# A change to a kernel

A Trainium2 kernel in Tile. Each change is traced through the code before it is run; then its result is given, and at the end why.

## The reference

~~~python
import numpy as np
import jax
import jax.numpy as jnp
def _softmax(x, axis=-1):
    return jax.nn.softmax(x, axis=axis)
def _gelu(x):
    return jax.nn.gelu(x, approximate=True)
def _silu(x):
    return jax.nn.silu(x)
def _sigmoid(x):
    return jax.nn.sigmoid(x)
def _layernorm(x, axis=-1, eps=1e-05):
    m = jnp.mean(x, axis=axis, keepdims=True)
    v = jnp.var(x, axis=axis, keepdims=True)
    return (x - m) / jnp.sqrt(v + eps)
def _scatter_add(tgt, idx, src, axis=0):
    return tgt.at[idx].add(src)
def _segment_sum(src, seg, n):
    return jax.ops.segment_sum(src, seg, n)
kernel_name = 'mk_seq_preln_d1_jaxref_r4_c6da50'
def setup_inputs(seed: int=0):
    np.random.seed(seed)
    _w = jnp.asarray
    def _L0_attn_setup():
        import jax, jax.numpy as jnp
        import numpy as np
        B, T, D = (4, 1024, 256)
        HD = 64
        H = D // HD
        C = 64
        key = jax.random.key(seed)
        k1, k2, k3 = jax.random.split(key, 3)
        out = jax.random.normal(k1, (B, T, D), jnp.float32)
        W_write = jax.random.normal(k2, (D, D), jnp.float32) * 0.03
        W_read = jax.random.normal(k3, (D, D), jnp.float32) * 0.03
        decay = jnp.full((H,), 4.6, jnp.float32)
        log_alpha = jnp.log(jnp.full((H,), 0.03, jnp.float32))
        return {'out': out, 'W_write': W_write, 'W_read': W_read, 'decay': decay, 'log_alpha': log_alpha}
    _L0_attn_in = _L0_attn_setup()
    def _L0_ffn_setup():
        import jax, jax.numpy as jnp
        import numpy as np
        NUM_EXPERTS = 8
        TOP_K = 2
        key = jax.random.key(seed)
        ks = jax.random.split(key, 6)
        B, S, D, F = (2, 512, 256, 1024)
        E = NUM_EXPERTS
        sd = 1.0 / np.sqrt(D)
        sf = 1.0 / np.sqrt(F)
        return {'x': jax.random.normal(ks[0], (B, S, D), dtype=jnp.float32), 'gate_w': jax.random.normal(ks[1], (E, D), dtype=jnp.float32) * sd, 'w1': jax.random.uniform(ks[2], (F, E, D), dtype=jnp.float32, minval=-sd, maxval=sd), 'b1': jax.random.uniform(ks[3], (E, F), dtype=jnp.float32, minval=-sd, maxval=sd), 'w2': jax.random.uniform(ks[4], (D, E, F), dtype=jnp.float32, minval=-sf, maxval=sf), 'b2': jax.random.uniform(ks[5], (E, D), dtype=jnp.float32, minval=-sf, maxval=sf)}
    _L0_ffn_in = _L0_ffn_setup()
    _d = {'L0_attn_out': _L0_attn_in['out'], 'L0_attn_W_write': _L0_attn_in['W_write'], 'L0_attn_W_read': _L0_attn_in['W_read'], 'L0_attn_decay': _L0_attn_in['decay'], 'L0_attn_log_alpha': _L0_attn_in['log_alpha'], 'L0_ffn_gate_w': _L0_ffn_in['gate_w'], 'L0_ffn_w1': _L0_ffn_in['w1'], 'L0_ffn_b1': _L0_ffn_in['b1'], 'L0_ffn_w2': _L0_ffn_in['w2'], 'L0_ffn_b2': _L0_ffn_in['b2']}
    _x0 = _d['L0_attn_out']
    _d['L0_attn_out'] = jax.random.normal(jax.random.fold_in(jax.random.key(seed), 1), (2, 2048, 256), dtype=_x0.dtype)
    del _x0
    return _d
def reference(L0_attn_out, L0_attn_W_write, L0_attn_W_read, L0_attn_decay, L0_attn_log_alpha, L0_ffn_gate_w, L0_ffn_w1, L0_ffn_b1, L0_ffn_w2, L0_ffn_b2):
    def _L0_attn_ref(out, W_write, W_read, decay, log_alpha):
        import jax, jax.numpy as jnp
        import numpy as np
        B, T, D = (4, 1024, 256)
        HD = 64
        H = D // HD
        C = 64
        Bb, Tt, Dd = out.shape
        d, Hh, Cc = (HD, D // HD, C)
        out32 = out.astype(jnp.float32)
        gamma = jax.nn.sigmoid(decay)
        log_gamma = jnp.log(gamma)
        v = (out32 @ W_write.T).reshape(Bb, Tt, Hh, d).transpose(0, 2, 1, 3)
        rk = out32.reshape(Bb, Tt, Hh, d).transpose(0, 2, 1, 3)
        wk = jnp.pad(rk[:, :, :-1], ((0, 0), (0, 0), (1, 0), (0, 0)))
        BH = Bb * Hh
        gamma_bh = jnp.tile(gamma, Bb)
        log_gamma_bh = jnp.tile(log_gamma, Bb)
        nC = Tt // Cc
        v_ch = v.reshape(BH, nC, Cc, d).transpose(1, 0, 2, 3)
        rk_ch = rk.reshape(BH, nC, Cc, d).transpose(1, 0, 2, 3)
        wk_ch = wk.reshape(BH, nC, Cc, d).transpose(1, 0, 2, 3)
        p = jnp.arange(Cc)
        diffs = jnp.clip(p[:, None] - 1 - p[None, :], 0)
        causal = p[:, None] > p[None, :]
        M = jnp.exp(diffs[None].astype(jnp.float32) * log_gamma_bh[:, None, None]) * causal[None]
        g_p = gamma_bh[:, None] ** p[None, :].astype(jnp.float32)
        g_w = gamma_bh[:, None] ** (Cc - 1 - p)[None, :].astype(jnp.float32)
        g_C = gamma_bh ** Cc
        def scan_fn(W, chunk):
            rk_c, wk_c, v_c = chunk
            inter = jnp.einsum('bij,bcj->bci', W, rk_c) * g_p[:, :, None]
            S = jnp.einsum('bcd,bkd->bck', rk_c, wk_c)
            intra = jnp.einsum('bck,bkd->bcd', S * M, v_c)
            W_new = g_C[:, None, None] * W + jnp.einsum('bci,bcj->bij', v_c * g_w[:, :, None], wk_c)
            return (W_new, inter + intra)
        W0 = jnp.zeros((BH, d, d), jnp.float32)
        _, reads = jax.lax.scan(scan_fn, W0, (rk_ch, wk_ch, v_ch))
        reads = reads.transpose(1, 0, 2, 3).reshape(Bb, Hh, Tt, d)
        alpha = jnp.exp(log_alpha)[None, :, None, None]
        reads = (alpha * reads).transpose(0, 2, 1, 3).reshape(Bb, Tt, Dd)
        return out + (reads @ W_read.T).astype(out.dtype)
    def _L0_ffn_ref(x, gate_w, w1, b1, w2, b2):
        import jax, jax.numpy as jnp
        import numpy as np
        NUM_EXPERTS = 8
        TOP_K = 2
        logits = jnp.einsum('bsd,ed->bse', x, gate_w)
        probs = jax.nn.softmax(logits, axis=-1)
        topk_probs, topk_idx = jax.lax.top_k(probs, TOP_K)
        oh = jax.nn.one_hot(topk_idx, NUM_EXPERTS, dtype=x.dtype)
        h = jnp.einsum('bsd,fed,bske->bskf', x, w1, oh)
        h = h + jnp.take(b1, topk_idx, axis=0)
        h = jax.nn.gelu(h)
        y = jnp.einsum('bskf,def,bske->bskd', h, w2, oh)
        y = y + jnp.take(b2, topk_idx, axis=0)
        out = jnp.sum(y * topk_probs[..., None], axis=-2)
        return out
    x = L0_attn_out
    x = x + _L0_attn_ref(_layernorm(x, axis=-1), L0_attn_W_write, L0_attn_W_read, L0_attn_decay, L0_attn_log_alpha)
    x = x + _L0_ffn_ref(_layernorm(x, axis=-1), L0_ffn_gate_w, L0_ffn_w1, L0_ffn_b1, L0_ffn_w2, L0_ffn_b2)
    return x
_drawn_inputs = setup_inputs
def setup_inputs(seed=0):
    import zlib
    import numpy as np
    out = dict(_drawn_inputs(seed))
    spreads = {'L0_attn_decay': (4.599999904632568, 0.2), 'L0_attn_log_alpha': (-3.5065579414367676, 0.2)}
    factors = {'L0_ffn_b1': 8.0, 'L0_ffn_b2': 8.0}
    for name, (base, spread) in spreads.items():
        noise = np.random.default_rng([zlib.crc32(name.encode()), seed]).standard_normal(out[name].shape)
        drawn = base * np.exp(spread * noise) if base else spread * noise
        out[name] = jnp.asarray(drawn.astype(out[name].dtype))
    for name, factor in factors.items():
        out[name] = (out[name] * factor).astype(out[name].dtype)
    return out
~~~

## The kernel

This version passes the check below.

~~~python
from contextlib import ExitStack
import concourse.bass as bass
import concourse.tile as tile
from concourse import mybir
from concourse.ap import dram_disjoint_views
from concourse.bass import IndirectOffsetOnAxis, ds
from concourse.masks import make_identity
from concourse._compat import with_exitstack
F32 = mybir.dt.float32
I32 = mybir.dt.int32
AF = mybir.ActivationFunctionType
ALU = mybir.AluOpType
AX = mybir.AxisListType
PSUM = bass.MemoryType.PSUM
ENG = mybir.EngineType
P = 128
B, T, D = 2, 2048, 256
H, HD = 4, 64
E, F = 8, 1024
N = B * T
NC = T // P
G = 4
NG = N // (G * P)
FC = F // P
SB = 128
RB = N + SB
ROW = D + E + 1
DUMMY = E * RB
EPS = 1e-5
def full_by(q):
    return max(0, -(-(2 * G * P * (q + 1) - E * (SB - 1)) // SB))
EARLY = [full_by(q) - (full_by(q - 1) if q else 0) for q in range(NG - 1)]
NMAX = (2 * N + E * (SB - 1)) // SB - sum(EARLY)
NTILE = sum(EARLY) + NMAX
@with_exitstack
def block_kernel(
    ctx: ExitStack,
    tc: tile.TileContext,
    x: bass.AP,
    wwT: bass.AP,
    wrT: bass.AP,
    wr: bass.AP,
    decay: bass.AP,
    log_alpha: bass.AP,
    gateT: bass.AP,
    w1: bass.AP,
    b1: bass.AP,
    w2: bass.AP,
    b2: bass.AP,
    out: bass.AP,
    slots: bass.AP,
):
    nc = tc.nc
    keep = ctx.enter_context(tc.tile_pool(name="keep", bufs=1))
    grp = ctx.enter_context(tc.tile_pool(name="grp", bufs=2))
    chk = ctx.enter_context(tc.tile_pool(name="chk", bufs=2))
    sml = ctx.enter_context(tc.tile_pool(name="sml", bufs=2))
    tok = ctx.enter_context(tc.tile_pool(name="tok", bufs=3))
    ps_t = ctx.enter_context(tc.tile_pool(name="ps_t", bufs=1, space=PSUM))
    ps_m = ctx.enter_context(tc.tile_pool(name="ps_m", bufs=3, space=PSUM))
    ps_s = ctx.enter_context(tc.tile_pool(name="ps_s", bufs=1, space=PSUM))
    ps_y = ctx.enter_context(tc.tile_pool(name="ps_y", bufs=2, space=PSUM))
    def one(shape, dt, name):
        return keep.tile(shape, dt, name=name)
    w2_sb = one([P, E, FC * D], F32, "w2_sb")
    b1_sb = one([P, E, FC], F32, "b1_sb")
    def load_x(p):
        xin = chk.tile([P, B, D], F32, tag="xin", name=f"xin_{p}", bufs=3)
        nc.sync.dma_start(xin, x.rearrange("b t d -> t b d")[p * P : (p + 1) * P])
        return xin
    ctx.enter_context(tc.manual_schedule(engines={ENG.PE, ENG.DVE, ENG.Activation, ENG.Pool, ENG.SP}))
    wwg = one([P, 2, D + E], F32, "wwg")
    wrg = one([P, 2, D + E], F32, "wrg")
    dec = one([P, 6], F32, "dec")
    lal = one([P, 2], F32, "lal")
    wr_sb = one([P, 2, D], F32, "wr_sb")
    xins = {0: load_x(0)}
    nc.scalar.dma_start(dec, decay)
    nc.scalar.dma_start(lal, log_alpha)
    nc.sync.dma_start(wwg[:, :, :D], wwT.rearrange("(c p) o -> p c o", p=P))
    nc.scalar.dma_start(wwg[:, :, D:], gateT.rearrange("(c p) e -> p c e", p=P))
    xins[1] = load_x(1)
    nc.scalar.dma_start(wrg[:, :, :D], wrT.rearrange("(c p) o -> p c o", p=P))
    nc.scalar.dma_start(wr_sb, wr.rearrange("(c p) o -> p c o", p=P))
    def iota(t, pattern, base, step):
        nc.gpsimd.iota(t, pattern, base=base, channel_multiplier=step, allow_small_or_imprecise_dtypes=True)
        return t
    ident = one([P, P], F32, "ident")
    make_identity(nc, ident)
    expo = one([P, G], F32, "expo")
    nc.gpsimd.memset(expo, -0.5)
    age = iota(one([P, P], F32, "age"), [[1, P]], -1, -1)
    pos = iota(one([P, P], F32, "pos"), [[1, P]], 0, 0)
    left = iota(one([P, 1], F32, "left"), [[0, 1]], P - 1, -1)
    neg = one([P, 6], F32, "neg")
    nc.vector.tensor_scalar(neg, dec, -1.0, None, ALU.mult)
    mag = one([P, 6], F32, "mag")
    nc.vector.tensor_tensor(mag, dec, neg, ALU.max)
    lg = one([P, 6], F32, "lg")
    nc.scalar.activation(lg, mag, AF.Exp, scale=-1.0)
    alpha = one([P, 2], F32, "alpha")
    nc.scalar.activation(alpha, lal, AF.Exp)
    nc.vector.tensor_scalar(neg, neg, 0.0, None, ALU.max)
    nc.vector.tensor_scalar(age, age, 0.0, None, ALU.max)
    def decays():
        nc.vector.tensor_scalar(lg, lg, 1.0, None, ALU.add)
        nc.scalar.activation(lg, lg, AF.Ln)
        yield
        nc.vector.tensor_tensor(lg, lg, neg, ALU.add)
        nc.vector.tensor_scalar(lg, lg, -1.0, None, ALU.mult)
        nc.vector.tensor_scalar(g_w, lg[:, 0:H], left, None, ALU.mult)
        for h in range(H):
            nc.scalar.activation(dmask[:, h % 2, h // 2, :], age, AF.Exp, scale=lg[:, h : h + 1])
        dmask4 = dmask.rearrange("p j g c -> p (j g) c")
        nc.gpsimd.affine_select(
            out=dmask4, in_=dmask4, pattern=[[0, H], [1, P]], compare_op=ALU.is_gt,
            fill=0.0, base=0, channel_multiplier=-1,
        )
        nc.scalar.activation(g_w, g_w, AF.Exp)
        nc.scalar.activation(g_c, lg[:, 4:6], AF.Exp, scale=float(P))
        for hh in range(2):
            nc.scalar.activation(g_p[:, hh, :], pos, AF.Exp, scale=lg[:, 4 + hh : 5 + hh])
        yield
    dmask = one([P, 2, 2, P], F32, "dmask")
    g_p = one([P, 2, P], F32, "g_p")
    g_w = one([P, H], F32, "g_w")
    g_c = one([P, 2], F32, "g_c")
    ones = one([P, P], F32, "ones")
    before = one([P, P], F32, "before")
    state = one([P, B, 2, HD], F32, "state")
    pcol = one([P, 1], F32, "pcol")
    empty = one([P, ROW], F32, "empty")
    ebase, e_of, rank_e = one([P, E], F32, "ebase"), one([P, E], F32, "e_of"), one([P, E], F32, "rank_e")
    carry, taken = one([P, E], F32, "carry"), one([P, E], F32, "taken")
    jj = one([P, NMAX], F32, "jj")
    token = one([P, NC, B], F32, "token")
    base_e = one([P, G, E], F32, "base_e")
    def setup_rest():
        nc.gpsimd.memset(ones, 1.0)
        nc.gpsimd.memset(state, 0.0)
        iota(pcol, [[0, 1]], 0, 1)
        nc.gpsimd.memset(empty, 0.0)
        nc.gpsimd.tensor_scalar(empty[:, ROW - 1 : ROW], pcol, float(N), None, ALU.add)
        nc.scalar.dma_start(slots[DUMMY : DUMMY + SB, :], empty)
        nc.scalar.dma_start(out[N : N + SB, :], empty[:, :D])
        nc.gpsimd.memset(before, 1.0)
        nc.gpsimd.affine_select(
            out=before, in_=before, pattern=[[1, P]], compare_op=ALU.is_gt,
            fill=0.0, base=0, channel_multiplier=-1,
        )
        iota(ebase, [[RB, E]], 0, 0)
        iota(e_of, [[1, E]], 0, 0)
        iota(rank_e, [[-1, E]], E, 0)
        nc.gpsimd.tensor_copy(carry, ebase)
        nc.gpsimd.tensor_copy(taken, ebase)
        iota(jj, [[1, NMAX]], 0, 0)
        iota(token, [[P, NC], [T, B]], 0, 1)
        nc.gpsimd.memset(base_e, 2.718281828459045)
        nc.scalar.dma_start(b1_sb, b1)
    slot_views = iter(dram_disjoint_views(slots, 2 * N // P + E + NTILE))
    out_views = iter(dram_disjoint_views(out, NC + NTILE))
    def behind(ins, names):
        for name in names:
            tc.add_manual_dep(
                ins.ins, name, mybir.DependencyInfo(mybir.DependencyClass.Sync, mybir.DependencyReason.DATA),
                reason="rows in DRAM",
            )
        names.clear()
    def wide(t, k):
        return t.unsqueeze(2).to_broadcast([P, t.shape[1], k])
    def by_e(t, n):
        return t.unsqueeze(1).to_broadcast([P, n, t.shape[1]])
    def rstd_of(var, n, name):
        ve = sml.tile([P, n], F32, tag=f"ve{n}", name=f"ve_{name}")
        nc.vector.tensor_scalar(ve, var, EPS, None, ALU.add)
        r = sml.tile([P, n], F32, tag=f"rstd{n}", name=f"rstd_{name}")
        nc.gpsimd.tensor_tensor(r, ve, expo[:, :n], ALU.pow)
        return ve, r
    def shift_of(mean, r, n, name):
        nm = sml.tile([P, n], F32, tag=f"shift{n}", name=f"shift_{name}")
        nc.vector.scalar_tensor_tensor(nm, mean, -1.0, r, ALU.mult, ALU.mult)
        return nm
    gsum = one([P, E], F32, "gsum")
    ys, wks, yTs, x1s, ups, stats2, rgs, wkgs = {}, {}, {}, {}, {}, {}, {}, {}
    shifts, decayed, vs, rdTs = {}, {}, {}, {}
    EASY = 6
    mark = {}
    landing = []
    def group_tiles(q):
        if q not in x1s:
            x1s[q] = grp.tile([P, G, D + E], F32, tag="x1", name=f"x1_{q}")
            stats2[q] = grp.tile([P, G, 2], F32, tag="mv2", name=f"mv2_{q}")
        return x1s[q], stats2[q]
    def norm_stats(p):
        xin = xins[p]
        st = sml.tile([P, B, 6], F32, tag="st", name=f"st_{p}")
        mv = sml.tile([P, B, 2], F32, tag="mv", name=f"mv_{p}", bufs=3)
        for b in range(B):
            nc.vector.bn_stats(st[:, b, :], xin[:, b, :])
            nc.vector.bn_aggr(mv[:, b, :], st[:, b, :])
        ups[p] = (mv, *rstd_of(mv[:, :, 1], B, f"a{p}"))
    def norm(p):
        xin = xins[p]
        mv, ve, rstd = ups[p]
        shift = shift_of(mv[:, :, 0], rstd, B, f"a{p}")
        y = chk.tile([P, B, D], F32, tag="y", name=f"y_{p}", bufs=3)
        for b in range(B):
            if 0 < p < EASY:
                nc.scalar.activation(
                    y[:, b, :], xin[:, b, :], AF.Identity, bias=shift[:, b : b + 1], scale=rstd[:, b : b + 1]
                )
            else:
                nc.vector.tensor_scalar(
                    y[:, b, :], xin[:, b, :], rstd[:, b : b + 1], shift[:, b : b + 1], ALU.mult, ALU.add
                )
        wk = chk.tile([P, B, D], F32, tag="wk", name=f"wk_{p}")
        if p == 0:
            nc.gpsimd.memset(wk[0:1, :, :], 0.0)
        else:
            nc.sync.dma_start(wk[0:1, :, :], ys[p - 1][127:128, :, :])
        nc.sync.dma_start(wk[1:113, :, :], y[0:112, :, :])
        nc.sync.dma_start(wk[113:128, :, :], y[112:127, :, :])
        ys[p], wks[p] = y, wk
        if p + 2 < NC:
            xins[p + 2] = load_x(p + 2)
        up = sml.tile([P, B], F32, tag="up", name=f"up_{p}")
        nc.vector.tensor_scalar(up, rstd, 1.0, None, ALU.add)
        shifts[p] = (shift, up)
    def sums(p):
        q, at = p // 2, 2 * (p % 2)
        xin, (shift, up) = xins.pop(p), shifts.pop(p)
        x1, _ = group_tiles(q)
        for b in range(B):
            nc.scalar.activation(
                x1[:, at + b, :D], xin[:, b, :], AF.Identity, bias=shift[:, b : b + 1], scale=up[:, b : b + 1]
            )
    def gate_parts(p):
        mv, ve, rstd = ups[p]
        std1 = sml.tile([P, B], F32, tag="std1", name=f"std1_{p}", bufs=3)
        nc.vector.tensor_tensor(std1, ve, rstd, ALU.mult)
        nc.vector.tensor_scalar(std1, std1, 1.0, None, ALU.add)
        mg = sml.tile([P, B, E], F32, tag="mg", name=f"mg_{p}", bufs=3)
        nc.vector.tensor_tensor(mg, wide(mv[:, :, 0], E), by_e(gsum, B), ALU.mult)
        ups[p] = (std1, mg)
    def transposes(p):
        yT = chk.tile([P, B, 2, P + 1], F32, tag="yT", name=f"yT_{p}")
        pt = ps_t.tile([P, B, 2, P], F32, tag="pt", name=f"pt_{p}")
        for b in range(B):
            for c in range(2):
                nc.tensor.transpose(pt[:, b, c, :], ys[p][:, b, c * P : (c + 1) * P], ident)
        if p == 0:
            nc.gpsimd.memset(yT[:, :, :, 0:1], 0.0)
            nc.vector.tensor_copy(yT[:, :, :, 1:], pt)
        else:
            nc.scalar.copy(yT[:, :, :, 0:1], yTs[p - 1][:, :, :, P : P + 1])
            nc.scalar.copy(yT[:, :, :, 1:], pt)
        yTs[p] = yT
    def scaled_reads(p):
        if p:
            rg = chk.tile([P, B, 2, P], F32, tag="rg", name=f"rg_{p}", bufs=1)
            nc.vector.tensor_tensor(
                rg, yTs[p][:, :, :, 1:], g_p.unsqueeze(1).to_broadcast([P, B, 2, P]), ALU.mult
            )
            rgs[p] = rg
    def scaled_writes(p):
        easy = nc.gpsimd if p < EASY else nc.vector
        if p < NC - 1:
            wkg = chk.tile([P, B, H, HD], F32, tag="wkg", name=f"wkg_{p}", bufs=1)
            for b in range(B):
                easy.tensor_tensor(
                    wkg[:, b], wks[p][:, b, :].rearrange("p (h d) -> p h d", h=H),
                    g_w.unsqueeze(2).to_broadcast([P, H, HD]), ALU.mult,
                )
            wkgs[p] = wkg
    def second_stats(p):
        q, at = p // 2, 2 * (p % 2)
        x1, mv2 = group_tiles(q)
        st2 = sml.tile([P, B, 6], F32, tag="st2", name=f"st2_{p}")
        for b in range(B):
            nc.vector.bn_stats(st2[:, b, :], x1[:, at + b, :D])
            nc.vector.bn_aggr(mv2[:, at + b, :], st2[:, b, :])
    def decay_state(p):
        decayed[p] = chk.tile([P, B, 2, HD], F32, tag="decayed", name="decayed", bufs=1)
        nc.gpsimd.tensor_tensor(
            decayed[p], state, g_c.unsqueeze(1).unsqueeze(3).to_broadcast([P, B, 2, HD]), ALU.mult
        )
    def result(p):
        q, at = p // 2, 2 * (p % 2)
        x1, _ = group_tiles(q)
        for b in range(B):
            pO = ps_m.tile([P, D + E], F32, tag="pm", name=f"pO_{p}_{b}")
            for c in range(2):
                nc.tensor.matmul(
                    pO, lhsT=rdTs[p][:, c, b * P : (b + 1) * P], rhs=wrg[:, c, :], start=(c == 0), stop=(c == 1)
                )
            nc.vector.tensor_tensor(x1[:, at + b, :], x1[:, at + b, :], pO, ALU.add)
            if b == B - 1:
                rows = next(out_views)[:N].rearrange("(b t) d -> t b d", b=B)
                landing.append(nc.sync.dma_start(rows[p * P : (p + 1) * P], x1[:, at : at + B, :D]).ins.name)
                second_stats(p)
            yield
    def attention(p):
        q, at = p // 2, 2 * (p % 2)
        first, last = p == 0, p == NC - 1
        x1, _ = group_tiles(q)
        yT = yTs[p]
        if not last:
            norm(p + 1)
        for b in range(B):
            pv = ps_m.tile([P, D + E], F32, tag="pm", name=f"pv_{p}_{b}")
            for c in range(2):
                nc.tensor.matmul(pv, lhsT=yT[:, b, c, 1:], rhs=wwg[:, c, :], start=(c == 0), stop=(c == 1))
            v = chk.tile([P, D + E], F32, tag="v", name=f"v_{p}_{b}")
            mark[0] = nc.scalar.copy(v, pv).ins.name
            vs[b] = v
        pS = ps_s.tile([P, 2, 512], F32, tag="pS", name=f"pS_{p}")
        for b in range(B):
            for hh in range(2):
                for j in range(2):
                    r = slice(j * HD, (j + 1) * HD)
                    nc.tensor.matmul(
                        pS[:, j, (2 * b + hh) * P : (2 * b + hh + 1) * P],
                        lhsT=yT[r, b, hh, 0:P], rhs=yT[r, b, hh, 1:], start=True, stop=True,
                    )
        A = chk.tile([P, 2, B, 2 * P], F32, tag="A", name=f"A_{p}", bufs=1)
        nc.vector.tensor_tensor(
            A, pS.rearrange("p j (b g) -> p j b g", b=B),
            dmask.rearrange("p j g c -> p j (g c)").unsqueeze(2).to_broadcast([P, 2, B, 2 * P]), ALU.mult,
        )
        if not last:
            decay_state(p)
        yield
        if first:
            gate_products()
            yield
            yield
        else:
            yield from result(p - 1)
        if not last:
            transposes(p + 1)
            sums(p + 1)
        gate_parts(p)
        std1, mg = ups.pop(p)
        for b in range(B):
            nc.vector.scalar_tensor_tensor(
                x1[:, at + b, D:], vs[b][:, D:], std1[:, b : b + 1], mg[:, b, :], ALU.mult, ALU.add
            )
        yield
        pR = ps_s.tile([P, 2, 512], F32, tag="pS", name=f"pR_{p}")
        for b in range(B):
            to = slice(b * P, (b + 1) * P)
            if not first:
                for hh in range(2):
                    for j in range(2):
                        r = slice(j * HD, (j + 1) * HD)
                        nc.tensor.matmul(
                            pR[r, hh, to], lhsT=state[r, b, hh, :], rhs=rgs[p][r, b, hh, :], start=True, stop=False,
                        )
            for hh in range(2):
                for j in range(2):
                    hs = slice((2 * hh + j) * HD, (2 * hh + j + 1) * HD)
                    nc.tensor.matmul(
                        pR[j * HD : (j + 1) * HD, hh, to], lhsT=vs[b][:, hs], rhs=A[:, j, b, hh * P : (hh + 1) * P],
                        start=first, stop=True,
                    )
        rdT = chk.tile([P, 2, B * P], F32, tag="rdT", name=f"rdT_{p}", bufs=1)
        mark[0] = nc.scalar.copy(rdT, pR[:, :, : B * P]).ins.name
        rdTs[p] = rdT
        if not last:
            pW = ps_m.tile([P, B, 2, HD], F32, tag="pm", name=f"pW_{p}")
            for b in range(B):
                for hh in range(2):
                    for j in range(2):
                        h = 2 * hh + j
                        nc.tensor.matmul(
                            pW[j * HD : (j + 1) * HD, b, hh, :], lhsT=wkgs[p][:, b, h, :],
                            rhs=vs[b][:, h * HD : (h + 1) * HD], start=True, stop=True,
                        )
            scaled_reads(p + 1)
            nc.vector.tensor_tensor(state, decayed.pop(p), pW, ALU.add)
        yield
        if p + 2 < NC:
            norm_stats(p + 2)
        if not last:
            scaled_writes(p + 1)
        yield
        yield
    placed = []
    filled = []
    def to_slots(index, rows):
        put = nc.gpsimd.indirect_dma_start(
            out=next(slot_views), out_offset=IndirectOffsetOnAxis(ap=index, axis=0), in_=rows, in_offset=None,
        )
        behind(put, [mark[0]])
        filled.append(put.ins.name)
        placed.append(put)
    def route(q):
        easy = nc.gpsimd if 2 * q + 3 < EASY else nc.vector
        x1, mv2 = x1s[q], stats2[q]
        _, rstd2 = rstd_of(mv2[:, :, 1], G, f"b{q}")
        for _ in range(3):
            yield
        pay = grp.tile([P, G, ROW], F32, tag="pay", name=f"pay_{q}", bufs=1)
        def mat(name):
            return sml.tile([P, G, E], F32, tag=name, name=f"{name}_{q}")
        def col(name):
            return sml.tile([P, G], F32, tag=name, name=f"{name}_{q}")
        pL, pr, mx = mat("pL"), mat("pr"), col("mx")
        easy.tensor_tensor(pL, wide(mv2[:, :, 0], E), by_e(gsum, G), ALU.mult)
        easy.tensor_tensor(pL, x1[:, :, D:], pL, ALU.subtract)
        easy.tensor_tensor(pL, pL, wide(rstd2, E), ALU.mult)
        for _ in range(2):
            yield
        shift2 = shift_of(mv2[:, :, 0], rstd2, G, f"b{q}")
        nc.vector.tensor_reduce(mx, pL, AX.X, ALU.max)
        yield
        easy.tensor_tensor(pr, pL, wide(mx, E), ALU.subtract)
        if easy is nc.vector:
            nc.gpsimd.tensor_tensor(pr[:, : G // 2], base_e[:, : G // 2], pr[:, : G // 2], ALU.pow)
        eq, oh0, oh1, ohs, sm = mat("eq"), mat("oh0"), mat("oh1"), mat("ohs"), col("sm")
        def pick(src, oh):
            nc.vector.tensor_tensor(eq, src, wide(mx, E), ALU.is_equal)
            nc.vector.tensor_tensor(eq, eq, by_e(rank_e, G), ALU.mult)
            nc.vector.tensor_reduce(sm, eq, AX.X, ALU.max)
            nc.vector.tensor_tensor(oh, by_e(rank_e, G), wide(sm, E), ALU.is_equal)
        def payload(i):
            nc.scalar.activation(
                pay[:, i, 0:D], x1[:, i, :D], AF.Identity, bias=shift2[:, i : i + 1], scale=rstd2[:, i : i + 1]
            )
        payload(0)
        pick(pL, oh0)
        yield
        if easy is nc.gpsimd:
            nc.scalar.activation(pr, pr, AF.Exp)
        payload(1)
        nc.vector.scalar_tensor_tensor(ohs, oh0, -1e30, pL, ALU.mult, ALU.add)
        nc.vector.tensor_reduce(mx, ohs, AX.X, ALU.max)
        pick(ohs, oh1)
        nc.vector.tensor_tensor(ohs, oh0, oh1, ALU.add)
        yield
        payload(2)
        yield
        payload(3)
        nc.vector.tensor_copy(
            pay[:, :, ROW - 1 : ROW], token[:, 2 * q : 2 * q + 2, :].rearrange("p c b -> p (c b)").unsqueeze(2)
        )
        if easy is nc.vector:
            nc.gpsimd.tensor_tensor(pr[:, G // 2 :], base_e[:, G // 2 :], pr[:, G // 2 :], ALU.pow)
        for _ in range(2):
            yield
        pK = ps_m.tile([P, 2, G * E], F32, tag="pm", name=f"pK_{q}")
        nc.tensor.matmul(pK[:, 0, :], lhsT=before, rhs=ohs.rearrange("p g e -> p (g e)"), start=True, stop=True)
        nc.tensor.matmul(pK[:, 1, :], lhsT=ones, rhs=ohs.rearrange("p g e -> p (g e)"), start=True, stop=True)
        cnt = sml.tile([P, 2, G * E], F32, tag="cnt", name=f"cnt_{q}")
        nc.vector.tensor_copy(cnt, pK)
        yield
        for i in range(G):
            es = slice(i * E, (i + 1) * E)
            easy.tensor_tensor(cnt[:, 0, es], cnt[:, 0, es], carry, ALU.add)
            easy.tensor_tensor(carry, carry, cnt[:, 1, es], ALU.add)
            if i == 1:
                yield
        yield
        nc.vector.tensor_reduce(sm, pr, AX.X, ALU.add)
        nc.vector.reciprocal(sm, sm)
        nc.vector.tensor_tensor(pr, pr, wide(sm, E), ALU.mult)
        nc.vector.tensor_tensor(pay[:, :, D : D + E], pr, ohs, ALU.mult)
        yield
        at = cnt[:, 0, :].rearrange("p (g e) -> p g e", e=E)
        slot_i = sml.tile([P, 2, G], I32, tag="slot_i", name=f"slot_i_{q}")
        for k, oh in enumerate((oh0, oh1)):
            nc.vector.tensor_tensor(oh, oh, at, ALU.mult)
            slot = sml.tile([P, G], F32, tag=f"slot{k}", name=f"slot_{q}_{k}")
            nc.vector.tensor_reduce(slot, oh, AX.X, ALU.add)
            nc.vector.tensor_copy(slot_i[:, k, :], slot)
            yield
        numbers = dispatch(q) if q < NG - 1 else dispatch_rest()
        for k in range(2):
            for i in range(G):
                to_slots(slot_i[:, k, i : i + 1], pay[:, i, :])
                yield
                next(numbers, None)
        yield from numbers
        tiles.extend(found)
        found.clear()
    tiles, found = [], []
    def whole(n_f, n, name):
        upto = sml.tile([P, E], F32, tag="upto", name=f"upto_{name}")
        nc.vector.tensor_copy(upto[:, 0:1], n_f[:, 0:1])
        for e in range(1, E):
            nc.vector.tensor_tensor(upto[:, e : e + 1], upto[:, e - 1 : e], n_f[:, e : e + 1], ALU.add)
        yield
        origin = sml.tile([P, E], F32, tag="origin", name=f"origin_{name}")
        nc.vector.tensor_tensor(origin, upto, n_f, ALU.subtract)
        nc.vector.scalar_tensor_tensor(origin, origin, -float(SB), taken, ALU.mult, ALU.add)
        tmp = sml.tile([P, n, E], F32, tag=f"tmp{n}", name=f"tmp_{name}", bufs=1)
        pick = sml.tile([P, n, E], F32, tag=f"pick{n}", name=f"pick_{name}", bufs=1)
        nc.vector.tensor_tensor(tmp, wide(jj[:, :n], E), by_e(upto, n), ALU.is_ge)
        ef = sml.tile([P, n], F32, tag=f"ef{n}", name=f"ef_{name}", bufs=1)
        nc.vector.tensor_reduce(ef, tmp, AX.X, ALU.add)
        nc.vector.tensor_tensor(pick, wide(ef, E), by_e(e_of, n), ALU.is_equal)
        yield
        nc.vector.tensor_tensor(tmp, pick, by_e(origin, n), ALU.mult)
        row = sml.tile([P, n], F32, tag=f"row{n}", name=f"row_{name}", bufs=1)
        nc.vector.tensor_reduce(row, tmp, AX.X, ALU.add)
        nc.vector.scalar_tensor_tensor(row, jj[:, :n], float(SB), row, ALU.mult, ALU.add)
        return ef, row, pick
    def dispatch(q):
        n = EARLY[q]
        if not n:
            return
        n_i = sml.tile([P, E], I32, tag="n_i", name=f"n_i_{q}")
        n_f = sml.tile([P, E], F32, tag="n_f", name=f"n_f_{q}")
        nc.vector.tensor_tensor(n_i, carry, taken, ALU.subtract)
        nc.vector.tensor_scalar(n_i, n_i, SB.bit_length() - 1, None, ALU.logical_shift_right)
        nc.vector.tensor_copy(n_f, n_i)
        yield
        ef, row, pick = yield from whole(n_f, n, str(q))
        t_e = one([P, n], I32, f"t_e_{q}")
        t_row = one([P, n], I32, f"t_row_{q}")
        hot = one([P, n, E], F32, f"hot_{q}")
        nc.vector.tensor_copy(t_row, row)
        nc.vector.tensor_copy(t_e, ef)
        yield
        nc.vector.tensor_copy(hot, pick)
        got = sml.tile([P, E], F32, tag="got", name=f"got_{q}")
        nc.vector.tensor_reduce(got, pick.rearrange("p n e -> p e n"), AX.X, ALU.add)
        nc.vector.scalar_tensor_tensor(taken, got, float(SB), taken, ALU.mult, ALU.add)
        found.extend((t_e[0:1, j : j + 1], t_row[0:1, j : j + 1], hot[:, j, :]) for j in range(n))
    def dispatch_rest():
        gap_i = one([P, E], I32, "gap_i")
        nc.vector.tensor_copy(gap_i, carry)
        n_i, n_f = one([P, E], I32, "n_i"), one([P, E], F32, "n_f")
        nc.vector.tensor_tensor(n_i, carry, taken, ALU.subtract)
        nc.vector.tensor_scalar(n_i, n_i, SB - 1, None, ALU.add)
        nc.vector.tensor_scalar(n_i, n_i, SB.bit_length() - 1, None, ALU.logical_shift_right)
        nc.vector.tensor_copy(n_f, n_i)
        for e in range(E):
            at = load(gap_i[0:1, e : e + 1], ENG.SP, DUMMY - SB)
            filled.append(nc.sync.dma_start(next(slot_views)[ds(at, SB), :], empty).ins.name)
        yield
        ef, row, _ = yield from whole(n_f, NMAX, "rest")
        yield
        act = one([P, NMAX], F32, "act")
        nc.vector.tensor_scalar(act, ef, float(E), None, ALU.is_lt)
        nc.vector.scalar_tensor_tensor(row, row, -float(DUMMY), act, ALU.add, ALU.mult)
        nc.vector.tensor_scalar(ef, ef, float(E - 1), None, ALU.min)
        tile_e, tile_row = one([P, NMAX], I32, "tile_e"), one([P, NMAX], I32, "tile_row")
        nc.vector.tensor_scalar(tile_row, row, float(DUMMY), None, ALU.add)
        nc.vector.tensor_copy(tile_e, ef)
        yield
        hot = one([P, NMAX, E], F32, "hot")
        nc.vector.tensor_tensor(hot, wide(ef, E), by_e(e_of, NMAX), ALU.is_equal)
        found.extend((tile_e[0:1, j : j + 1], tile_row[0:1, j : j + 1], hot[:, j, :]) for j in range(NMAX))
    got, ready = {}, {}
    stream = {"asked": 0, "piece": 0}
    due = []
    added = []
    def load(src, engine, most):
        _, (value,) = nc.values_load_multi_w_load_instructions(
            src, [engine], min_val=0, max_val=most, bass_reorder=False
        )
        return value
    def ask(t):
        e_at, row_at, _ = tiles[t]
        r0, ev = load(row_at, ENG.SP, DUMMY), load(e_at, ENG.SP, E - 1)
        xg = tok.tile([P, ROW], F32, tag="xg", name=f"xg_{t}", bufs=4)
        behind(nc.sync.dma_start(xg, next(slot_views)[ds(r0, SB), :]), filled)
        b2c = tok.tile([P, D], F32, tag="b2c", name=f"b2c_{t}", bufs=4)
        nc.sync.dma_start(b2c, b2[ds(ev, 1), :].to_broadcast([P, D]))
        w1c = tok.tile([P, 2, F], F32, tag="w1c", name=f"w1c_{t}", bufs=4)
        nc.sync.dma_start(
            w1c.rearrange("p c f -> p (c f)"), w1.rearrange("e p n -> (e p) n")[ds(ev * P, P), :]
        )
        got[t] = (xg, b2c, w1c)
    def ask_on(upto):
        while stream["asked"] < min(upto, len(tiles)):
            ask(stream["asked"])
            stream["asked"] += 1
    def prepare(t):
        e_at, _, hot = tiles[t]
        xg, b2c, w1c = got.pop(t)
        px = ps_t.tile([P, 2, SB], F32, tag="pt", name=f"px_{t}")
        for c in range(2):
            nc.tensor.transpose(px[:, c, :], xg[:, c * P : (c + 1) * P], ident)
        xT = tok.tile([P, 2, SB], F32, tag="xT", name=f"xT_{t}", bufs=2)
        nc.vector.tensor_copy(xT, px)
        yield
        ev = load(e_at, ENG.DVE, E - 1)
        b1c = tok.tile([P, FC], F32, tag="b1c", name=f"b1c_{t}")
        nc.vector.tensor_copy(b1c.unsqueeze(1), b1_sb[:, ds(ev, 1), :])
        at = load(e_at, ENG.PE, E - 1)
        yield
        cw = tok.tile([P, E], F32, tag="cw", name=f"cw_{t}", bufs=2)
        nc.vector.tensor_tensor(cw, xg[:, D : D + E], hot, ALU.mult)
        wt = tok.tile([P, 1], F32, tag="wt", name=f"wt_{t}")
        nc.vector.tensor_reduce(wt, cw, AX.X, ALU.add)
        dest = tok.tile([P, 1], I32, tag="dest", name=f"dest_{t}", bufs=6)
        nc.vector.tensor_copy(dest, xg[:, ROW - 1 : ROW])
        ready[t] = dict(xT=xT, b1c=b1c, w1c=w1c, at=at, wt=wt, dest=dest, b2c=b2c)
    LAG = 3
    coming = []
    def second(t, fc, hT):
        r = ready[t]
        if fc == 0:
            r["py"] = ps_y.tile([P, D], F32, tag="py", name=f"py_{t}")
        nc.tensor.matmul(
            r["py"], lhsT=hT, rhs=w2_sb[:, ds(r["at"], 1), fc * D : (fc + 1) * D].rearrange("p a d -> p (a d)"),
            start=(fc == 0), stop=(fc == FC - 1),
        )
        if fc == FC - 1:
            yo = tok.tile([P, D], F32, tag="yo", name=f"yo_{t}")
            nc.vector.tensor_tensor(yo, r["py"], r["b2c"], ALU.add)
            nc.vector.tensor_scalar(yo, yo, r["wt"], None, ALU.mult)
            add = nc.gpsimd.indirect_dma_start(
                out=next(out_views), out_offset=IndirectOffsetOnAxis(ap=r["dest"], axis=0),
                in_=yo, in_offset=None, compute_op=ALU.add,
            )
            behind(add, landing + added)
            landing.clear()
            added[:] = [add.ins.name]
            del ready[t]
    def piece():
        t, fc = divmod(stream["piece"], FC)
        if t >= len(tiles):
            return False
        if t not in ready:
            ask_on(t + 1)
            if not coming:
                coming.append(prepare(t))
            for _ in coming.pop():
                pass
        if fc == 1:
            ask_on(t + 4)
        if fc >= 3 and t + 1 < len(tiles) and t + 1 not in ready:
            ask_on(t + 2)
            if not coming:
                coming.append(prepare(t + 1))
            if next(coming[0], True):
                coming.pop()
        r = ready[t]
        ph = ps_m.tile([P, SB], F32, tag="pm", name=f"ph_{t}_{fc}")
        for c in range(2):
            nc.tensor.matmul(
                ph, lhsT=r["w1c"][:, c, fc * P : (fc + 1) * P], rhs=r["xT"][:, c, :],
                start=(c == 0), stop=(c == 1),
            )
        hT = tok.tile([P, SB], F32, tag="hT", name=f"hT_{t}_{fc}", bufs=6)
        mark[0] = nc.scalar.activation(hT, ph, AF.Gelu_apprx_tanh, bias=r["b1c"][:, fc : fc + 1]).ins.name
        due.append((t, fc, hT))
        while len(due) > LAG:
            second(*due.pop(0))
        stream["piece"] += 1
        return True
    start = decays()
    norm_stats(0)
    next(start)
    norm(0)
    transposes(0)
    norm_stats(1)
    next(start)
    sums(0)
    setup_rest()
    for c in range(2):
        nc.vector.tensor_scalar(wrg[:, c, :D], wrg[:, c, :D], alpha[:, c : c + 1], None, ALU.mult)
    scaled_writes(0)
    STEPS = 7
    routing = []
    def advance(n):
        placed.clear()
        for _ in range(n):
            if routing and not placed and next(routing[0], routing) is routing:
                routing.pop()
    def pieces_by(p, k):
        n = 0.0
        for q, count in enumerate(EARLY):
            share = (p * STEPS + k + 1 - (2 * q + 4) * STEPS) / (2 * STEPS)
            n += count * FC * min(max(share, 0), 1)
        return int(n)
    def gate_products():
        pg = ps_m.tile([P, 3, E], F32, tag="pm", name="pg")
        for m in range(2):
            for c in range(2):
                nc.tensor.matmul(
                    pg[:, m, :], lhsT=wr_sb[:, c, m * P : (m + 1) * P], rhs=wwg[:, c, D:], start=(c == 0), stop=(c == 1)
                )
        for c in range(2):
            nc.tensor.matmul(pg[:, 2, :], lhsT=ones, rhs=wwg[:, c, D:], start=(c == 0), stop=(c == 1))
        for m in range(2):
            nc.vector.tensor_scalar(wrg[:, m, D:], pg[:, m, :], alpha[:, m : m + 1], None, ALU.mult)
        nc.vector.tensor_copy(gsum, pg[:, 2, :])
    for p in range(NC):
        for k, _ in enumerate(attention(p)):
            if k % 3 == 0 and 3 * p + k // 3 < E:
                nc.scalar.dma_start(w2_sb[:, 3 * p + k // 3, :], w2[3 * p + k // 3])
            if p % 2 == 0 and p and k == 2:
                routing.append(route(p // 2 - 1))
            todo = pieces_by(p, k) - stream["piece"]
            if todo <= 0 or p <= EASY + 1:
                advance(3)
            for _ in range(todo):
                piece()
                advance(1)
        if p % 2:
            while routing:
                advance(1)
        ask_on(stream["piece"] // FC + 2)
    for _ in result(NC - 1):
        piece()
    routing.append(route(NG - 1))
    while piece():
        advance(1)
        if not routing:
            ask_on(stream["piece"] // FC + 4)
    while routing:
        advance(1)
    while piece():
        pass
    while due:
        second(*due.pop(0))
def kernel(
    L0_attn_out, L0_attn_W_write, L0_attn_W_read, L0_attn_decay, L0_attn_log_alpha,
    L0_ffn_gate_w, L0_ffn_w1, L0_ffn_b1, L0_ffn_w2, L0_ffn_b2,
):
    import numpy as np
    import concourse.bacc as bacc
    from concourse.bass_utils import run_bass_kernel_spmd
    def by_pair(a):
        return np.repeat(np.asarray(a).reshape(2, 2).T, HD, axis=0)
    decay = np.asarray(L0_attn_decay)
    w1 = np.asarray(L0_ffn_w1).transpose(1, 2, 0).reshape(E, 2, P, F).transpose(0, 2, 1, 3)
    w2 = np.asarray(L0_ffn_w2).transpose(1, 2, 0).reshape(E, FC, P, D).transpose(0, 2, 1, 3)
    ins = {
        "x": L0_attn_out,
        "wwT": np.asarray(L0_attn_W_write).T,
        "wrT": np.asarray(L0_attn_W_read).T,
        "wr": L0_attn_W_read,
        "decay": np.concatenate([np.broadcast_to(decay, (P, H)), by_pair(decay)], axis=1),
        "log_alpha": by_pair(L0_attn_log_alpha),
        "gateT": np.asarray(L0_ffn_gate_w).T,
        "w1": w1.reshape(E, P, 2 * F),
        "b1": np.asarray(L0_ffn_b1).reshape(E, FC, P).transpose(2, 0, 1),
        "w2": w2.reshape(E, P, FC * D),
        "b2": L0_ffn_b2,
    }
    nc = bacc.Bacc("TRN2", target_bir_lowering=False, num_devices=1)
    arrays, args = {}, []
    for name, a in ins.items():
        a = np.ascontiguousarray(a)
        arrays[f"in_{name}"] = a
        args.append(nc.dram_tensor(f"in_{name}", a.shape, mybir.dt.from_np(a.dtype), kind="ExternalInput").ap())
    out = nc.dram_tensor("out_0", (N + SB, D), F32, kind="ExternalOutput").ap()
    slots = nc.dram_tensor("slots", (DUMMY + SB, ROW), F32, kind="Internal").ap()
    with tile.TileContext(nc) as tc:
        block_kernel(tc, *args, out, slots)
    r = run_bass_kernel_spmd(nc, [arrays], core_ids=[0])
    return r.results[0]["out_0"][:N].reshape(B, T, D)
~~~

## The check

Each version is built for the chip and then run in the instruction-level simulator with its race detector on. The run must end, and the outputs must be finite and agree with the reference within bounds. A version can fail by a data race, a semaphore race, a deadlock, NaN or inf, wrong values, a read of memory that it has not written, or a refusal by the build. The simulator fills memory that was never written with NaN and refuses most reads of bytes that still belong to an earlier tile. Tile gives a tile its slot at its first write; tiles of one tag take their slots in the order in which the code first writes them, while other ready work may be reordered; a deadlock over slots is found when the kernel is built.

## Change 1, to the kernel above

~~~diff
--- before.py
+++ after.py
@@ -398,8 +398,7 @@
         easy = nc.gpsimd if 2 * q + 3 < EASY else nc.vector
         x1, mv2 = x1s[q], stats2[q]
         _, rstd2 = rstd_of(mv2[:, :, 1], G, f"b{q}")
-        for _ in range(3):
-            yield
+        yield
         pay = grp.tile([P, G, ROW], F32, tag="pay", name=f"pay_{q}", bufs=1)
         def mat(name):
             return sml.tile([P, G, E], F32, tag=name, name=f"{name}_{q}")
@@ -408,63 +407,58 @@
         pL, pr, mx = mat("pL"), mat("pr"), col("mx")
         easy.tensor_tensor(pL, wide(mv2[:, :, 0], E), by_e(gsum, G), ALU.mult)
         easy.tensor_tensor(pL, x1[:, :, D:], pL, ALU.subtract)
+        yield
         easy.tensor_tensor(pL, pL, wide(rstd2, E), ALU.mult)
-        for _ in range(2):
-            yield
         shift2 = shift_of(mv2[:, :, 0], rstd2, G, f"b{q}")
+        yield
+        def payload(i):
+            nc.scalar.activation(
+                pay[:, i, 0:D], x1[:, i, :D], AF.Identity, bias=shift2[:, i : i + 1], scale=rstd2[:, i : i + 1]
+            )
         nc.vector.tensor_reduce(mx, pL, AX.X, ALU.max)
-        yield
-        easy.tensor_tensor(pr, pL, wide(mx, E), ALU.subtract)
-        if easy is nc.vector:
-            nc.gpsimd.tensor_tensor(pr[:, : G // 2], base_e[:, : G // 2], pr[:, : G // 2], ALU.pow)
+        payload(0)
+        yield
         eq, oh0, oh1, ohs, sm = mat("eq"), mat("oh0"), mat("oh1"), mat("ohs"), col("sm")
         def pick(src, oh):
             nc.vector.tensor_tensor(eq, src, wide(mx, E), ALU.is_equal)
             nc.vector.tensor_tensor(eq, eq, by_e(rank_e, G), ALU.mult)
             nc.vector.tensor_reduce(sm, eq, AX.X, ALU.max)
             nc.vector.tensor_tensor(oh, by_e(rank_e, G), wide(sm, E), ALU.is_equal)
-        def payload(i):
-            nc.scalar.activation(
-                pay[:, i, 0:D], x1[:, i, :D], AF.Identity, bias=shift2[:, i : i + 1], scale=rstd2[:, i : i + 1]
-            )
-        payload(0)
+        easy.tensor_tensor(pr, pL, wide(mx, E), ALU.subtract)
+        payload(1)
         pick(pL, oh0)
         yield
         if easy is nc.gpsimd:
             nc.scalar.activation(pr, pr, AF.Exp)
-        payload(1)
+        else:
+            nc.gpsimd.tensor_tensor(pr[:, : G // 2], base_e[:, : G // 2], pr[:, : G // 2], ALU.pow)
+        payload(2)
         nc.vector.scalar_tensor_tensor(ohs, oh0, -1e30, pL, ALU.mult, ALU.add)
         nc.vector.tensor_reduce(mx, ohs, AX.X, ALU.max)
         pick(ohs, oh1)
         nc.vector.tensor_tensor(ohs, oh0, oh1, ALU.add)
         yield
-        payload(2)
-        yield
         payload(3)
         nc.vector.tensor_copy(
             pay[:, :, ROW - 1 : ROW], token[:, 2 * q : 2 * q + 2, :].rearrange("p c b -> p (c b)").unsqueeze(2)
         )
         if easy is nc.vector:
             nc.gpsimd.tensor_tensor(pr[:, G // 2 :], base_e[:, G // 2 :], pr[:, G // 2 :], ALU.pow)
-        for _ in range(2):
-            yield
+        yield
         pK = ps_m.tile([P, 2, G * E], F32, tag="pm", name=f"pK_{q}")
         nc.tensor.matmul(pK[:, 0, :], lhsT=before, rhs=ohs.rearrange("p g e -> p (g e)"), start=True, stop=True)
         nc.tensor.matmul(pK[:, 1, :], lhsT=ones, rhs=ohs.rearrange("p g e -> p (g e)"), start=True, stop=True)
         cnt = sml.tile([P, 2, G * E], F32, tag="cnt", name=f"cnt_{q}")
+        nc.vector.tensor_reduce(sm, pr, AX.X, ALU.add)
+        nc.vector.reciprocal(sm, sm)
+        nc.vector.tensor_tensor(pr, pr, wide(sm, E), ALU.mult)
+        nc.vector.tensor_tensor(pay[:, :, D : D + E], pr, ohs, ALU.mult)
         nc.vector.tensor_copy(cnt, pK)
         yield
         for i in range(G):
             es = slice(i * E, (i + 1) * E)
             easy.tensor_tensor(cnt[:, 0, es], cnt[:, 0, es], carry, ALU.add)
             easy.tensor_tensor(carry, carry, cnt[:, 1, es], ALU.add)
-            if i == 1:
-                yield
-        yield
-        nc.vector.tensor_reduce(sm, pr, AX.X, ALU.add)
-        nc.vector.reciprocal(sm, sm)
-        nc.vector.tensor_tensor(pr, pr, wide(sm, E), ALU.mult)
-        nc.vector.tensor_tensor(pay[:, :, D : D + E], pr, ohs, ALU.mult)
         yield
         at = cnt[:, 0, :].rearrange("p (g e) -> p g e", e=E)
         slot_i = sml.tile([P, 2, G], I32, tag="slot_i", name=f"slot_i_{q}")
@@ -473,7 +467,8 @@
             slot = sml.tile([P, G], F32, tag=f"slot{k}", name=f"slot_{q}_{k}")
             nc.vector.tensor_reduce(slot, oh, AX.X, ALU.add)
             nc.vector.tensor_copy(slot_i[:, k, :], slot)
-            yield
+            if k == 0:
+                yield
         numbers = dispatch(q) if q < NG - 1 else dispatch_rest()
         for k in range(2):
             for i in range(G):
@@ -665,16 +660,16 @@
         nc.vector.tensor_scalar(wrg[:, c, :D], wrg[:, c, :D], alpha[:, c : c + 1], None, ALU.mult)
     scaled_writes(0)
     STEPS = 7
+    LATE = 5
+    BUSY = 8
     routing = []
-    def advance(n):
-        placed.clear()
-        for _ in range(n):
-            if routing and not placed and next(routing[0], routing) is routing:
-                routing.pop()
+    def advance():
+        if routing and next(routing[0], routing) is routing:
+            routing.pop()
     def pieces_by(p, k):
         n = 0.0
         for q, count in enumerate(EARLY):
-            share = (p * STEPS + k + 1 - (2 * q + 4) * STEPS) / (2 * STEPS)
+            share = (p * STEPS + k + 1 - (2 * max(q, 1) + LATE) * STEPS) / (2 * STEPS)
             n += count * FC * min(max(share, 0), 1)
         return int(n)
     def gate_products():
@@ -692,28 +687,29 @@
     for p in range(NC):
         for k, _ in enumerate(attention(p)):
             if k % 3 == 0 and 3 * p + k // 3 < E:
-                nc.scalar.dma_start(w2_sb[:, 3 * p + k // 3, :], w2[3 * p + k // 3])
+                nc.sync.dma_start(w2_sb[:, 3 * p + k // 3, :], w2[3 * p + k // 3])
             if p % 2 == 0 and p and k == 2:
                 routing.append(route(p // 2 - 1))
             todo = pieces_by(p, k) - stream["piece"]
-            if todo <= 0 or p <= EASY + 1:
-                advance(3)
-            for _ in range(todo):
+            if p < BUSY:
+                advance()
+            for i in range(todo):
                 piece()
-                advance(1)
-        if p % 2:
+                if p >= BUSY and (i % 2 == 0 or i == todo - 1):
+                    advance()
+        if p % 2 and p >= BUSY:
             while routing:
-                advance(1)
+                advance()
         ask_on(stream["piece"] // FC + 2)
     for _ in result(NC - 1):
         piece()
     routing.append(route(NG - 1))
     while piece():
-        advance(1)
+        advance()
         if not routing:
             ask_on(stream["piece"] // FC + 4)
     while routing:
-        advance(1)
+        advance()
     while piece():
         pass
     while due:
~~~

### Trace

1. The diff, in order:
 - `route`, head: yields after `rstd_of` go from three to one. A yield goes between the two `pL` updates, and `payload` is defined earlier.
 - `route`, middle: `payload(0..3)` move one step earlier. `pr = pL - mx` moves behind `payload(0)`. The first half pow moves behind `pick(pL, oh0)`.
 - `route`, counts: the softmax sum and `pay[:, :, D : D + E]` move between the `pK` matmuls and the copy to `cnt`. The yields around the `carry` loop shrink.
 - `route`, slots: the yield after the `k == 1` slot goes.
 - Driver: `advance(n)` becomes `advance()`, the `placed` limit goes, and `LATE = 5` and `BUSY = 8` come in. `pieces_by` shifts.
 - Driver: the `w2_sb` loads move from `nc.scalar` to `nc.sync`. The drain at odd `p` applies only from `p >= BUSY`.

2. Does a moved read in `route` come before its writer? `payload(i)` reads `shift2` and `rstd2`, both written before the third yield. `pr` is written from `mx` before the later `nc.vector.tensor_reduce(mx, ohs, ...)`, and program order makes that a tracked write after read. The pow or Exp follows the subtract. `ohs` is final after `tensor_tensor(ohs, oh0, oh1)`, before `pay[:, :, D : D + E]` reads it. Column `ROW - 1` and columns `0:D` are written before `to_slots`. Every byte of `pay` has a writer.

3. `sm` is used by `pick` for both masks, then for the softmax sum. `pick(ohs, oh1)` has read it by then, on the same engine and tracked by Tile. The vector reduce waits for the second half pow on Pool. That pow is traced before it and needs only an earlier vector subtract, so no cycle forms.

4. `pK` holds one `pm` slot of three while the vector queue runs four small operations before the copy. Those operations need Pool's pow (or ScalarE's Exp) and no later PE work. The slot is freed.

5. `nc.sync.dma_start(w2_sb[:, e, :], w2[e])`: SP may issue a DMA into SBUF, and the shapes are unchanged. The indices `3 * p + k // 3` with `k % 3 == 0` cover 0, 1, 2 at p = 0 (k = 0, 3, 6), 3 to 5 at p = 1 and 6, 7 at p = 2. All eight are loaded before the first piece, which is at p = 7 (step 9).

6. How many calls exhaust one `route`? Yields by hand: after `rstd_of` 1, after subtract 2, after `shift2` 3, after `payload(0)` 4, after `pick(pL, oh0)` 5, after `ohs` 6, after `payload(3)` 7, after `cnt` 8, after the `carry` loop 9, after the `k == 0` slot 10, then eight `to_slots` yields, 18. `dispatch` gives at most four yields, consumed by the eight `next(numbers, None)`. So 19 calls are needed, and the 19th performs `tiles.extend(found)`.

7. How many calls come before the next route is appended? `attention` yields seven times: after `decay_state`, two in `result` (or the two plain ones for p = 0), after the gate columns, after `pW`, and two at the end. `STEPS = 7` agrees. `route(0)` is appended at p = 2, k = 2, and that step already advances it. With `if p < BUSY: advance()` there is one call per step: k = 2..6 at p = 2 gives 5, p = 3 gives 7 (12 in all), p = 4 with k = 0, 1 gives 14. At p = 3 the drain is off, since `if p % 2 and p >= BUSY:` is false.

8. At p = 4, k = 2, `routing.append(route(1))` makes the list `[route(0), route(1)]`, with five calls of `route(0)` outstanding. Which entry leaves at the end? `next(routing[0], routing) is routing` tests the first entry, but `routing.pop()` removes the last. Calls 15 to 19 fall on k = 2..6 of p = 4. The 19th finishes `route(0)`, and `pop()` discards `route(1)`, which was never started. At p = 5, k = 0 the exhausted `route(0)` again returns the sentinel and is popped. The list is empty until p = 6, k = 2, where `route(2)` is appended. Nothing else creates `route(1)`. In the version before, the unconditional `while routing` at odd `p` kept the list at one entry, so the wrong end of the list did not matter.

9. Does the loss crash something first? `full_by` is 1, 9, 17, 25, ..., so `EARLY` is `[1, 8, 8, 8, 8, 8, 8]`, sum 49. `NMAX` is 9208 // 128 - 49 = 22, and `NTILE` is 71. At p = 7, k = 0, `pieces_by` is int(72 / 14) = 5 and one tile exists, so pieces 0 to 4 run. Later calls reach `t = 1 >= len(tiles)` and return False, and `stream["piece"]` stays at 8. No index error follows.

10. `route(2)`: 12 calls by the end of p = 7. At p = 8, k = 0, `todo` = int(72 * 8 / 14) - 8 = 41 - 8 = 33, giving 17 advances on even `i`. It needs 7, so it ends before `route(3)` is appended at k = 2. `route(3)` is drained by the end of p = 9, and later pairs likewise drain at odd p. Only `route(1)` is lost.

11. Are the tiles of `dispatch(2)` real? Groups 0 and 2 give 2048 assignments, hence at least ceil((2048 - 1016) / 128) = 9 full blocks in all, of which 1 was taken. Its 8 tiles are full and written. At the end 7168 assignments are routed and 41 tiles taken. The rest needs at most 63 - 41 = 22 tiles, which equals `NMAX`. `carry` simply skips group 1, so slot rows stay contiguous, and gaps are filled from `empty`. No unwritten slot row is read, and the view iterators are used less than their lengths.

12. The `behind` lists: `filled` and `landing` names are appended as before, and `added` chains the accumulating DMAs. Dropping `placed` only changes how densely the indirect stores are issued. Each store still has its own view and its name in `filled`.

13. What does the output hold for group 1? `result(2)` and `result(3)` store `x1` for positions 256 to 511 of both batches, finite. No `pay` rows with those 512 token numbers ever reach `slots`, so no tile adds their expert output. The reference adds two gelu experts weighted by `topk_probs` plus `b2` scaled by 8. That is a contribution of roughly 0.1 in magnitude, absent from one row in eight.

14. Weighing: the loss of `route(1)` is decided while the kernel is built and holds on every schedule. The race, slot and unwritten-read suspicions closed on printed lines. The remaining doubt is only how loose the bounds are, and a whole missing FFN term over 512 tokens should exceed them. The forecast is a run that ends with finite but wrong values.

Verdict before the run: it gives wrong values (chance of passing: 4 in 100).

### Result

The version gave wrong values.

~~~text
output 0 (2, 2048, 256): relative error 2.012e-02 (under 2e-2 is asked for); farthest at (0, 350, 40): -0.1105991005897522 for -0.948715090751648
~~~

## Trying a fix

Step 8 found it: `routing.pop()` in `advance` discards `route(1)` as `route(0)` ends. Its group holds positions 256 to 511, hence the farthest error at (0, 350, 40) and 2.012e-02 against 2e-2. Each route must finish before the next is appended; `pop(0)` alone would delay the reads of `x1_1`.

~~~diff
--- before.py
+++ after.py
@@ -690,4 +690,6 @@
                 nc.sync.dma_start(w2_sb[:, 3 * p + k // 3, :], w2[3 * p + k // 3])
             if p % 2 == 0 and p and k == 2:
+                while routing:
+                    advance()
                 routing.append(route(p // 2 - 1))
             todo = pieces_by(p, k) - stream["piece"]
~~~

The list never holds two routes, so either end of it is the right one. `route(0)` has 14 of 19 calls at p = 4, k = 2 and drains in five more. `route(1)` reaches `payload(3)` in call 7, and eight calls precede `sums(6)`, so the two `x1` slots turn over. All 8192 assignments leave at most 22 tiles for `dispatch_rest`, which is `NMAX`. A hidden order fault around the newly run `route(1)` is the smaller risk. Chance of passing: 88 in 100.

The patched version passed the check.

The pass confirms that `route(1)` is no longer lost. The patch cures that, and gives up spreading the last five calls of `route(0)` and `route(1)`, and the last call of `route(2)`, over later steps, as well as any overlap of two routes. "Each route must finish before the next" is too strong: overlapping routes need advancing in time and removal of the finished entry. With the drain in place either end is right; `routing.pop(0)` would stay right if two routes did overlap. The patched version was not run on a chip.

## Why change 1 failed

A generator that signals its end has to be the entry that is removed. The rule comes from the Python code itself: `routing[0]` is the oldest entry, `pop()` takes the newest. In the kernel that passed, the unconditional drain at odd `p` emptied the list before each append, so both were one entry. The built program lacks the lost routing instructions, so a chip would return the same wrong rows (not run).

The trace in hindsight. Step 8 decided it, on the call counts of steps 6 and 7, which hold when recounted, as do the 41 + 22 tiles of step 11. Step 14's "should exceed them" was a guess about the bounds: it held by little. Step 13's "roughly 0.1 in magnitude" was also an estimate, not derived there; the farthest element is off by about 0.84. The patched version drains before each append in the loop over `p`, so the loss in step 8 and what steps 9 to 11 derive from it describe the failing version only; `EARLY`, `NMAX` and `NTILE` are the same in both.

To carry over. When a change lets a list of pending generators hold more than one entry, check that the entry removed is the one that finished, by counting calls to exhaustion against calls before the next append.
